# A change to a kernel

A Trainium2 kernel in Tile for eight cores. Each change is traced through the code before it is run; then its result is given, and at the end why.

## The inputs

From the reference program:

~~~python
kernel_name = 'mk_conv_seq_d2_conv_nchw256_cc1be4'
~~~

The reference program's inputs, by name, type and shape, before any split over the cores:

~~~text
x: bfloat16 [32, 256, 32, 32]
L0_conv_Wg: bfloat16 [128, 256]
L0_conv_bg: bfloat16 [128]
L0_conv_Wth: bfloat16 [128, 256]
L0_conv_bth: bfloat16 [128]
L0_conv_Wph: bfloat16 [128, 256]
L0_conv_bph: bfloat16 [128]
L0_conv_Ww: bfloat16 [256, 128]
L0_conv_bw: bfloat16 [256]
L0_conv_gamma: bfloat16 [256]
L0_conv_beta: bfloat16 [256]
L1_conv_weights: bfloat16 [256, 256, 3, 3]
L1_conv_gamma: bfloat16 [256]
L1_conv_beta: bfloat16 [256]
~~~

## The kernel

This version passes the check below.

~~~python
import math
import ml_dtypes
import numpy as np
from concourse import bass, mybir
from concourse.libnrt import (
    PhysicalAddress,
    get_dma_mask_from_physical,
    logical_to_physical_core_id,
)
BF16 = mybir.dt.bfloat16
F16 = mybir.dt.float16
F32 = mybir.dt.float32
AF = mybir.ActivationFunctionType
ALU = mybir.AluOpType
ET = mybir.EngineType
AX = mybir.AxisListType
GROUPS = [list(range(8))]
J = 4
HW = 1024
PW = 34
EPS = 1e-5
G = 4
NPIX = 32 * HW
O_X = 0
O_U = 16384
O_YP = 28672
O_ZZ = 36864
O_REC = 53248
O_P = 36864
O_TH = 69632
O_PH = 73728
O_G = 77824
O_YN = 84064
O_SGN = 90112
O_HS = 99328
O_UP = 108544
O_RAW = 117760
O_A = 127232
O_WY = 136576
O_V = 153664
O_YC = 153664
O_ZERO = 157760
def input_shard_spec():
    return {"x": (("core_a", "core_b", "hbm"), None, None, None)}
def kernel(tc, ins, outs):
    nc = tc.nc
    out = outs[0]
    x_in = ins["x"]
    eye = np.eye(128, dtype=np.float32)
    identb_d = nc.inline_tensor(eye.astype(ml_dtypes.bfloat16), name="c_identb")
    with (
        tc.sbuf_pool(name="misc", bufs=1) as misc,
        tc.sbuf_pool(name="main", bufs=1) as main,
    ):
        xall = main.tile([128, J, 2, HW], BF16, name="x", offset=O_X)
        xt = [xall[:, j] for j in range(J)]
        wsm = misc.tile([128, 3, 256], BF16, name="wsm")
        ww = misc.tile([128, 2, 128], BF16, name="ww")
        identb = misc.tile([128, 128], BF16, name="identb")
        identh = misc.tile([128, 128], F16, name="identh")
        vecb = misc.tile([128, 16], BF16, name="vecb")
        vec = misc.tile([128, 16], F32, name="vec")
        raw = [main.tile([128, 2304], BF16, name=f"raw{h}", offset=O_RAW + h * 4608) for h in range(2)]
        def xview(j):
            return x_in[j].rearrange("(k p) h w -> p k (h w)", p=128)
        nc.scalar.dma_start(out=identb[:], in_=identb_d[:, :])
        for i, n in enumerate(("L0_conv_Wth", "L0_conv_Wph")):
            nc.scalar.dma_start(out=wsm[:, i, :], in_=ins[n][:, :])
        for k in range(2):
            nc.sync.dma_start(out=xt[0][:, k, :], in_=xview(0)[:, k, :])
        nc.sync.dma_start(out=wsm[:, 2, :], in_=ins["L0_conv_Wg"][:, :])
        with nc.allow_non_contiguous_dma("small vectors"):
            nc.gpsimd.dma_start(out=vecb[:, 0:1], in_=ins["L0_conv_bth"].rearrange("(p o) -> p o", o=1))
        nc.scalar.dma_start(out=ww[:], in_=ins["L0_conv_Ww"].rearrange("(k p) c -> p k c", p=128))
        nc.sync.dma_start(out=xt[1], in_=xview(1))
        wv = ins["L1_conv_weights"].rearrange("(k p) i a b -> k p (i a b)", p=128)
        for h in range(2):
            nc.sync.dma_start(out=raw[h][:], in_=wv[h])
        nc.sync.dma_start(out=xt[2], in_=xview(2))
        nc.sync.dma_start(out=xt[3], in_=xview(3))
        with nc.allow_non_contiguous_dma("small vectors"):
            for c, n in ((4, "L0_conv_gamma"), (6, "L0_conv_beta")):
                nc.sync.dma_start(out=vecb[:, c : c + 2], in_=ins[n].rearrange("(k p) -> p k", p=128))
            for c, n in ((8, "L1_conv_gamma"), (12, "L1_conv_beta")):
                for half in range(2):
                    nc.sync.dma_start(
                        out=vecb[half * 64 : half * 64 + 64, c : c + 4], in_=ins[n].rearrange("(g p) -> p g", p=64)
                    )
        nc.vector.tensor_copy(identh[:], identb[:])
        mhalf = misc.tile([128, 2], F32, name="mhalf")
        nc.gpsimd.memset(mhalf[:], -0.5)
        st1 = misc.tile([128, 2, 9, 6], F32, name="st1")
        mv1 = misc.tile([128, 2, 2], F32, name="mv1")
        rcv1 = misc.tile([128, 8, 4], F32, name="rcv1")
        gl1 = misc.tile([128, 2, 2], F32, name="gl1")
        s1 = misc.tile([128, 2], F32, name="s1")
        t1 = misc.tile([128, 2], F32, name="t1")
        tmp1 = misc.tile([128, 2], F32, name="tmp1")
        nm1 = misc.tile([128, 2], F32, name="nm1")
        asum = misc.tile([128, 2], F32, name="asum")
        asp = misc.tile([128, 2, 2], F32, name="asp")
        asg = misc.tile([128, 4], F32, name="asg")
        en = misc.tile([128, 4], F32, name="en")
        acc = misc.tile([128, G, 15], F32, name="acc")
        nc.gpsimd.memset(acc[:], 0.0)
        rsall = misc.tile([128, J, 8, 1], F32, name="rsall")
        inr = misc.tile([128, 2], F32, name="inr")
        inrb = misc.tile([128, 2], BF16, name="inrb")
        ones = misc.tile([128, 1], BF16, name="ones")
        flag = misc.tile([1, 1], mybir.dt.int32, name="flag")
        nc.gpsimd.memset(ones[:], 1.0)
        diag = misc.tile([128, 2, 128], F16, name="diag")
        W1 = misc.tile([128, 2, 3, 64], BF16, name="W1")
        wT = misc.tile([128, 6, 128], BF16, name="wT")
        wwT = misc.tile([128, 2, 128], BF16, name="wwT")
        wyall = main.tile([128, J, 2, HW], F16, name="wy", offset=O_WY)
        wy = [wyall[:, j] for j in range(J)]
        U = main.tile([128, 2, 12, 256], BF16, name="U", offset=O_U)
        sgn = [main.tile([128, 9, 256], BF16, name=f"sgn{h}", offset=O_SGN + h * 4608) for h in range(2)]
        up = [main.tile([128, 2, 3, 256], BF16, name=f"up{h}", offset=O_UP + h * 3072) for h in range(2)]
        e02 = main.tile([128, 2, 3, 256], BF16, name="e02", offset=O_UP + 6144)
        def sign_weights(h, part):
            isl = slice(part * 128, part * 128 + 128)
            nc.scalar.activation(
                sgn[h][:, :, isl].rearrange("p t i -> p i t"),
                raw[h][:].rearrange("p (i t) -> p i t", t=9)[:, isl], AF.Sign,
            )
        def abs_weights(h, part):
            nc.vector.tensor_reduce(
                asp[:, h, part : part + 1], raw[h][:, part * 1152 : part * 1152 + 1152], AX.X, ALU.add,
                apply_absolute_value=True,
            )
            if part == 1:
                nc.vector.tensor_tensor(asum[:, h : h + 1], asp[:, h, 0:1], asp[:, h, 1:2], ALU.add)
        def prep_weights(h):
            nc.gpsimd.tensor_tensor(e02[:, h], sgn[h][:, 0:3], sgn[h][:, 6:9], ALU.add)
            nc.gpsimd.tensor_tensor(up[h][:, 0], e02[:, h], sgn[h][:, 3:6], ALU.add)
            nc.gpsimd.tensor_tensor(up[h][:, 1], e02[:, h], sgn[h][:, 3:6], ALU.subtract)
        def utrans(ps_tile, h, k, grp, eng):
            pt = ps_tile()
            for e in range(6):
                kk, kx = grp * 2 + e // 3, e % 3
                isl = slice(k * 128, (k + 1) * 128)
                if kk == 0:
                    src = sgn[h][:, kx, isl]
                elif kk == 3:
                    src = sgn[h][:, 6 + kx, isl]
                else:
                    src = up[h][:, kk - 1, kx, isl]
                nc.tensor.transpose(pt[:, e * 128 : (e + 1) * 128], src, identb[:])
            if eng is not None:
                evacuate_u(pt, h, k, grp, eng)
        def evacuate_u(pt, h, k, grp, eng):
            for half in range(2):
                e = grp * 6 + half * 3
                dst = U[:, k, e : e + 3, h * 128 : (h + 1) * 128]
                srcp = pt[:, half * 384 : half * 384 + 384].rearrange("p (e o) -> p e o", o=128)
                sc = 0.5 if half != grp else 1.0
                if eng == "v":
                    nc.vector.tensor_scalar_mul(dst, srcp, sc)
                else:
                    nc.scalar.activation(dst, srcp, AF.Copy, scale=sc)
        def w1trans(ps_tile):
            pt = ps_tile(BF16, 1024)
            for k in range(2):
                for kx in range(3):
                    e = k * 3 + kx
                    nc.tensor.transpose(
                        pt[:, e * 64 : e * 64 + 64], sgn[0][0:64, 3 + kx, k * 128 : (k + 1) * 128], identb[0:64, 0:64]
                    )
            nc.vector.tensor_copy(W1[:].rearrange("p a b c -> p (a b c)"), pt[:, :384])
        with tc.psum_pool(name="psA", bufs=1) as psA:
            def mm(dtype=F32, n=512):
                return psA.tile([128, n], dtype, name="mm", tag="mm", bufs=4)
            zero = main.tile([128, 512], BF16, name="zero", offset=O_ZERO)
            nc.vector.memset(zero[:], 0.0)
            def warm(n):
                ps = mm()
                for _ in range(n):
                    nc.tensor.matmul(ps[:], zero[:, :128], zero[:], start=True, stop=True)
            th, ph, gT, P, yn = {}, {}, {}, {}, {}
            def wtrans():
                pw = mm(BF16, 1024)
                for i in range(3):
                    for k in range(2):
                        q = i * 2 + k
                        nc.tensor.transpose(
                            pw[:, q * 128 : (q + 1) * 128], wsm[:, i, k * 128 : (k + 1) * 128], identb[:]
                        )
                nc.vector.tensor_copy(wT[:].rearrange("p a b -> p (a b)"), pw[:, :768])
            def wwtrans():
                pw = mm(BF16, 1024)
                for k in range(2):
                    nc.tensor.transpose(pw[:, k * 128 : (k + 1) * 128], ww[:, k, :], identb[:])
                nc.vector.tensor_copy(wwT[:].rearrange("p a b -> p (a b)"), pw[:, :256])
            pending = []
            def later(evacuate, wait=True):
                if wait:
                    pending.append(evacuate)
                else:
                    evacuate()
            def project(j, wi, n):
                d = ph if wi else th
                if n == 0:
                    o = (O_PH if wi else O_TH) + j % 2 * 2048
                    d[j] = main.tile([128, HW], F16, name=f"{'ph' if wi else 'th'}{j}", offset=o)
                ps = mm()
                for k in range(2):
                    nc.tensor.matmul(
                        ps[:], wT[:, wi * 2 + k, :], xt[j][:, k, n * 512 : (n + 1) * 512],
                        start=(k == 0), stop=(k == 1),
                    )
                dsl = d[j][:, n * 512 : (n + 1) * 512]
                if wi == 0 and j != 1 and j + n != 1:
                    later(lambda: nc.scalar.activation(dsl, ps[:], AF.Identity, bias=vec[:, 0:1]), j > 1)
                elif wi == 0:
                    nc.vector.tensor_scalar_add(dsl, ps[:], vec[:, 0:1])
                else:
                    nc.vector.tensor_copy(dsl, ps[:])
            def project_g(j, q):
                if q == 0:
                    gT[j] = main.tile([128, 8, 129], F16, name=f"g{j}", offset=O_G + j % 3 * 2080)
                    nc.gpsimd.memset(gT[j][:, :, 128:129], 1.0)
                ps = mm()
                for t in range(4):
                    m = q * 4 + t
                    for k in range(2):
                        nc.tensor.matmul(
                            ps[:, t * 128 : (t + 1) * 128], xt[j][:, k, m * 128 : (m + 1) * 128], wT[:, 4 + k, :],
                            start=(k == 0), stop=(k == 1),
                        )
                nc.vector.tensor_copy(
                    gT[j][:, q * 4 : q * 4 + 4, :128], ps[:].rearrange("p (t c) -> p t c", c=128)
                )
            def qkv(j):
                return [
                    lambda: project(j, 1, 0), lambda: project(j, 0, 0), lambda: project(j, 0, 1),
                    lambda: project(j, 1, 1), lambda: project_g(j, 0), lambda: project_g(j, 1),
                ]
            def ftile(j, m):
                if m == 0:
                    P[j] = main.tile([128, 8, HW], F16, name=f"P{j}", offset=O_P + (j % 2) * 16384)
                ps = psA.tile([128, HW], F32, name="f", tag="f", bufs=2)
                for n in range(2):
                    nc.tensor.matmul(
                        ps[:, n * 512 : (n + 1) * 512], ph[j][:, m * 128 : (m + 1) * 128],
                        th[j][:, n * 512 : (n + 1) * 512], start=True, stop=True,
                    )
                nc.scalar.activation(P[j][:, m, :], ps[:], AF.Exp)
            ypsum = {}
            def ytile(j, t):
                if t == 0:
                    yn[j] = main.tile([128, 8, 128], F16, name=f"yn{j}", offset=O_YN + (j % 2) * 2048)
                if t % 2 == 0 or (j == J - 1 and t == 7):
                    ypsum[j] = mm()
                ps = ypsum[j]
                o = (t % 2) * 129
                for m in range(8):
                    nc.tensor.matmul(
                        ps[:, o : o + 129], P[j][:, m, t * 128 : (t + 1) * 128], gT[j][:, m, :],
                        start=(m == 0), stop=(m == 7),
                    )
                last = j == J - 1 and t >= 6
                if t % 2 == 1 or last:
                    a = 0 if t % 2 == 0 or not last else 1
                    b = t % 2 + 1
                    v = ps[:, :258].rearrange("p (t c) -> p t c", c=129)[:, a:b]
                    tsl = slice(t - t % 2 + a, t + 1)
                    rs = rsall[:, j, tsl, :]
                    nc.vector.reciprocal(rs, v[:, :, 128:129])
                    nc.vector.tensor_tensor(
                        yn[j][:, tsl, :], v[:, :, :128], rs.broadcast_to([128, b - a, 128]), ALU.mult
                    )
            yc = {}
            def ytrans(j, n, tiles=range(4), eng="v"):
                a, b = tiles[0] * 128, tiles[-1] * 128 + 128
                pt = mm(F16, 1024)
                for t in tiles:
                    nc.tensor.transpose(pt[:, t * 128 : (t + 1) * 128], yn[j][:, n * 4 + t, :], identh[:])
                if tiles[0] == 0:
                    yc[j, n] = main.tile([128, 512], F16, name=f"yc{j}{n}", offset=O_YC + (j * 2 + n) % 4 * 1024)
                if eng == "v":
                    nc.vector.tensor_copy(yc[j, n][:, a:b], pt[:, a:b])
                else:
                    nc.scalar.copy(yc[j, n][:, a:b], pt[:, a:b])
            def wyout(j, n):
                for h in range(2):
                    ps = mm()
                    nc.tensor.matmul(ps[:], wwT[:, h, :], yc[j, n][:], start=True, stop=True)
                    nc.vector.bn_stats(st1[:, h, j * 2 + n, :], ps[:])
                    later(lambda h=h, ps=ps: nc.scalar.copy(wy[j][:, h, n * 512 : (n + 1) * 512], ps[:]))
            def fbank(dtype=F32, n=HW):
                return psA.tile([128, n], dtype, name="f", tag="f", bufs=2)
            def wyout_late(j, n, a, b):
                w = b - a
                ps = [mm()[:, :512]] if w < 512 else [fbank()[:, :512], fbank()[:, :512]]
                part = [ps[0][:, :w], ps[-1][:, 512 - w :]]
                for h in range(2):
                    nc.tensor.matmul(part[h], wwT[:, h, :], yc[j, n][:, a:b], start=True, stop=True)
                slot = 8 if a else j * 2 + n
                def stats(h):
                    nc.vector.bn_stats(st1[:, h, slot, :], part[h])
                    if w == 512:
                        nc.scalar.copy(wy[j][:, h, n * 512 : n * 512 + 512], part[h])
                    elif h == 1:
                        nc.scalar.copy(
                            wy[j][:, :, n * 512 + a : n * 512 + b], ps[0].rearrange("p (h c) -> p h c", h=2))
                return lambda: stats(0), lambda: stats(1)
            def in_range():
                r = rsall[:].rearrange("p a b c -> p (a b c)")
                junk = misc.tile([128, J * 8], BF16, name="junk")
                nc.vector.tensor_scalar(
                    junk[:], r, 1.0 / 60000.0, 0.0, ALU.is_ge, ALU.add, accum_out=inr[:, 0:1])
                nc.vector.tensor_scalar(
                    junk[:], r, 1.0 / 64.0, 0.0, ALU.is_le, ALU.add, accum_out=inr[:, 1:2])
            def count_flag(ps):
                for c in range(2):
                    nc.tensor.matmul(ps[0:1, 0:1], inrb[:, c : c + 1], ones[:], start=(c == 0), stop=(c == 1))
            def set_flag(ps):
                nc.vector.tensor_scalar(flag[:], ps[0:1, 0:1], float(2 * 128 * J * 8), None, ALU.not_equal)
            def shift1(k):
                nc.vector.scalar_tensor_tensor(
                    t1[:, k : k + 1], nm1[:, k : k + 1], s1[:, k : k + 1], vec[:, 6 + k : 7 + k], ALU.mult, ALU.add
                )
            def local_stats():
                for h in range(2):
                    nc.vector.bn_aggr(mv1[:, h, :], st1[:, h, :, :].rearrange("p a b -> p (a b)"))
                nc.vector.tensor_tensor(tmp1[:], mv1[:, :, 0], mv1[:, :, 0], ALU.mult)
                nc.vector.tensor_tensor(mv1[:, :, 1], tmp1[:], mv1[:, :, 1], ALU.add)
            def unsafe():
                return nc.values_load(flag[:], min_val=0, max_val=1) != 0
            def safe_attention(scratch, scores):
                o = 158784
                thf = main.tile([128, HW], F32, name="thf", offset=o)
                phf = main.tile([128, HW], F32, name="phf", offset=o + 4096)
                Ps = main.tile([128, HW], F16, name="Ps", offset=o + 8192)
                PT = main.tile([128, 8, 128], F16, name="PT", offset=o + 10240)
                gs = main.tile([128, 8, 128], F16, name="gs", offset=o + 12288)
                ys = main.tile([128, HW], F16, name="ys", offset=o + 14336)
                ycs = main.tile([128, 512], F16, name="ycs", offset=o + 16384)
                xs = main.tile([128, 2, HW], BF16, name="xs", offset=o + 17408)
                tht = main.tile([128, 128], F32, name="tht", offset=o + 21504)
                mx = misc.tile([128, 3], F32, name="mx")
                p0, p1 = scratch[0][:], scratch[1][:]
                p0h = p0.bitcast(F16)
                ps2 = scores[:]
                xf = xall[:].rearrange("p j k n -> p (j k n)")
                wyf = wyall[:].rearrange("p j k n -> p (j k n)")
                stf = st1[:].rearrange("p h a b -> p h (a b)")
                with tc.For_i(0, J) as j:
                    nc.vector.tensor_copy(xs[:].rearrange("p k n -> p (k n)"), xf[:, bass.ds(j * 2048, 2048)])
                    for wi, d in ((0, thf), (1, phf)):
                        for n in range(2):
                            for k in range(2):
                                nc.tensor.matmul(
                                    p0, wT[:, wi * 2 + k, :], xs[:, k, n * 512 : (n + 1) * 512],
                                    start=(k == 0), stop=(k == 1),
                                )
                            nsl = slice(n * 512, (n + 1) * 512)
                            if wi == 0:
                                nc.vector.tensor_scalar_add(d[:, nsl], p0, vec[:, 0:1])
                            else:
                                nc.vector.tensor_copy(d[:, nsl], p0)
                    for m in range(8):
                        for k in range(2):
                            nc.tensor.matmul(
                                p1[:, m % 4 * 128 : m % 4 * 128 + 128],
                                xs[:, k, m * 128 : (m + 1) * 128], wT[:, 4 + k, :],
                                start=(k == 0), stop=(k == 1),
                            )
                        if m % 4 == 3:
                            nc.vector.tensor_copy(gs[:, m - 3 : m + 1, :].rearrange("p t c -> p (t c)"), p1)
                    with tc.For_i(0, HW, 128) as t:
                        nc.vector.tensor_copy(tht[:], thf[:, bass.ds(t, 128)])
                        for n in range(2):
                            nsl = slice(n * 512, (n + 1) * 512)
                            nc.tensor.matmul(ps2[:, nsl], tht[:], phf[:, nsl], start=True, stop=True)
                        nc.vector.tensor_reduce(mx[:, 0:1], ps2, AX.X, ALU.max)
                        nc.vector.tensor_scalar_mul(mx[:, 0:1], mx[:, 0:1], -1.0)
                        nc.scalar.activation(Ps[:], ps2, AF.Exp, bias=mx[:, 0:1], accum_out=mx[:, 1:2])
                        for m in range(8):
                            nc.tensor.transpose(
                                p0h[:, m * 128 : (m + 1) * 128], Ps[:, m * 128 : (m + 1) * 128], identh[:]
                            )
                        nc.vector.tensor_copy(PT[:].rearrange("p a b -> p (a b)"), p0h)
                        for m in range(8):
                            nc.tensor.matmul(p1[:, :128], PT[:, m, :], gs[:, m, :], start=(m == 0), stop=(m == 7))
                        nc.vector.reciprocal(mx[:, 2:3], mx[:, 1:2])
                        nc.vector.tensor_scalar_mul(ys[:, bass.ds(t, 128)], p1[:, :128], mx[:, 2:3])
                    for n in range(2):
                        for t in range(4):
                            q = n * 4 + t
                            nc.tensor.transpose(
                                p0h[:, t * 128 : (t + 1) * 128], ys[:, q * 128 : (q + 1) * 128], identh[:]
                            )
                        nc.vector.tensor_copy(ycs[:], p0h[:, :512])
                        for h in range(2):
                            nc.tensor.matmul(p1, wwT[:, h, :], ycs[:], start=True, stop=True)
                            nc.vector.bn_stats(stf[:, h, bass.ds(j * 12 + n * 6, 6)], p1)
                            if n == 1:
                                nc.vector.bn_stats(st1[:, h, 7, :], p1[:, :256])
                                nc.vector.bn_stats(st1[:, h, 8, :], p1[:, 256:])
                            nc.scalar.copy(wyf[:, bass.ds(j * 2048 + (h * HW + n * 512), 512)], p1)
            with tc.manual_schedule(engines={ET.PE, ET.Activation, ET.DVE}):
                nc.scalar.activation(tmp1[:], mhalf[:], AF.Exp)
                warm(8)
                wtrans()
                warm(4)
                nc.vector.tensor_copy(vec[:, 0:1], vecb[:, 0:1])
                for piece in qkv(0)[:4]:
                    piece()
                fill = qkv(0)[4:] + [wwtrans] + qkv(1)
                for m in range(8):
                    ftile(0, m)
                    for piece in fill[: 2 if m < 2 else 1]:
                        piece()
                    fill = fill[2 if m < 2 else 1 :]
                abs_weights(0, 0)
                assert not fill
                for j in range(J - 1):
                    fill = {t: [] for t in range(8)}
                    if j + 2 < J:
                        for t, piece in zip((0, 2, 4, 5, 1, 7), qkv(j + 2)):
                            fill[t].append(piece)
                    if j > 0:
                        fill[1].append(lambda: ytrans(j - 1, 1))
                        fill[3].append(lambda: wyout(j - 1, 1))
                    fill[5].append(lambda: ytrans(j, 0))
                    fill[6].append(lambda: wyout(j, 0))
                    if j < 2:
                        fill[1].append(lambda: sign_weights(j, 0))
                        fill[5].append(lambda: sign_weights(j, 1))
                        fill[7].append(lambda: prep_weights(j))
                        fill[4].append(lambda: abs_weights(j, 1))
                    if j == 1:
                        fill[0].append(lambda: abs_weights(1, 0))
                    if j == 2:
                        for q in range(2):
                            fill[(2, 4)[q]].append(lambda q=q: utrans(lambda: mm(BF16, 1024), 0, q // 2, q % 2, "v"))
                    for t in range(8):
                        ftile(j + 1, t)
                        while pending:
                            pending.pop(0)()
                        ytile(j, t)
                        for piece in fill[t]:
                            piece()
                j = J - 1
                utrans(lambda: fbank(BF16, 2 * HW), 0, 1, 0, "s")
                ytile(j, 0)
                ytrans(j - 1, 1)
                utrans(lambda: fbank(BF16, 2 * HW), 0, 1, 1, "s")
                while pending:
                    pending.pop(0)()
                ytile(j, 1)
                w1trans(mm)
                ytile(j, 2)
                late = wyout_late(j - 1, 1, 0, 512)
                late[0]()
                ytile(j, 3)
                ytile(j, 4)
                late[1]()
                ytile(j, 5)
                ytrans(j, 0, eng="s")
                ytile(j, 6)
                ytile(j, 7)
                ytrans(j, 1, (0, 1), eng="s")
                late = wyout_late(j, 0, 0, 512)
                in_range()
                u0 = mm(BF16, 1024)
                utrans(lambda: u0, 1, 0, 0, None)
                ytrans(j, 1, (2, 3), eng="s")
                evacuate_u(u0, 1, 0, 0, "s")
                for piece in late:
                    piece()
                nc.vector.tensor_copy(inrb[:], inr[:])
                late = wyout_late(j, 1, 0, 256)
                for piece in late:
                    piece()
                late = wyout_late(j, 1, 256, 512)
                flag_ps = mm()
                count_flag(flag_ps)
                late[0]()
                set_flag(flag_ps)
                late[1]()
                utrans(lambda: fbank(BF16, 2 * HW), 1, 0, 1, "s")
                u2, u3 = mm(BF16, 1024), fbank(BF16, 2 * HW)
                utrans(lambda: u2, 1, 1, 0, None)
                utrans(lambda: u3, 1, 1, 1, None)
                local_stats()
                scratch = [mm(), mm()]
                scores = fbank()
                idle = mm()
                nc.tensor.matmul(idle[:], zero[:, :128], zero[:], start=True, stop=True)
                with tc.If(unsafe(), preferred_fallthrough_block=False):
                    safe_attention(scratch, scores)
                    local_stats()
                evacuate_u(u2, 1, 1, 0, "s")
                evacuate_u(u3, 1, 1, 1, "s")
                for _ in range(5):
                    nc.tensor.matmul(idle[:], zero[:, :128], zero[:], start=True, stop=True)
            nc.vector.tensor_copy(vec[:, 4:16], vecb[:, 4:16])
            nc.vector.tensor_scalar_mul(vec[:, 4:6], vec[:, 4:6], math.sqrt(8.0))
            nc.vector.tensor_scalar_mul(vec[:, 8:12], vec[:, 8:12], math.sqrt(NPIX))
            with tc.collective(replica_groups=GROUPS, shared_outs=[rcv1[:]], sems=48) as cc:
                inc = cc.remote_dma_broadcast_einops(
                    rcv1[:], mv1[:].rearrange("p a b -> p (a b)"), remote_sem=cc.sems[0], repeat="R p f -> S p R f"
                )
                cc.wait_inc(cc.sems[0], inc, acquire=[rcv1[:]])
            with nc.allow_non_contiguous_dma("small vectors"):
                for half in range(2):
                    for q in range(2):
                        nc.sync.dma_start(
                            out=asg[half * 64 : half * 64 + 64, q::2], in_=asum[q * 64 : q * 64 + 64, :]
                        )
            nc.gpsimd.tensor_scalar_mul(asg[:], asg[:], 1.0 / (2304.0 * math.sqrt(EPS * NPIX)))
            nc.gpsimd.tensor_tensor(asg[:], asg[:], asg[:], ALU.mult)
            with tc.manual_schedule(engines={ET.DVE}):
                nc.vector.tensor_reduce(
                    gl1[:].rearrange("p a b -> p (a b)"), rcv1[:].rearrange("p r f -> p f r"), AX.X, ALU.add
                )
                nc.vector.scalar_tensor_tensor(
                    tmp1[:], gl1[:, :, 0], -0.125, gl1[:, :, 0], ALU.mult, ALU.mult
                )
                nc.vector.tensor_tensor(tmp1[:], tmp1[:], gl1[:, :, 1], ALU.add)
                nc.vector.tensor_scalar(tmp1[:], tmp1[:], 0.0, 8.0 * EPS, ALU.max, ALU.add)
                nc.gpsimd.tensor_tensor(tmp1[:], tmp1[:], mhalf[:], ALU.pow)
                nc.vector.tensor_scalar_mul(nm1[:], gl1[:, :, 0], -0.125)
                nc.vector.tensor_copy(wwT[0:1, 0, 0:1], identb[0:1, 0:1])
                nc.vector.tensor_tensor(s1[:], tmp1[:], vec[:, 4:6], ALU.mult)
        V = {}
        at = {}
        for j in range(J):
            for k in range(2):
                o = (O_A if j < 2 else O_RAW) + (j % 2 * 2 + k) * 2336
                at[j, k] = main.tile([128, PW * PW], BF16, name=f"a{j}{k}", offset=o)
                nc.gpsimd.memset(at[j, k][:], 0.0)
        rec = [main.tile([128, 7, 512], BF16, name=f"rec{i}", offset=O_REC + i * 7168) for i in range(12)]
        zz = main.tile([128, G, J, 512], BF16, name="zz", offset=O_ZZ)
        with tc.psum_pool(name="psB", bufs=1) as psB:
            def bank():
                return psB.tile([128, 512], F32, name="M", tag="M", bufs=8)
            def aview(j, k):
                return at[j, k][:].rearrange("p (h w) -> p h w", w=PW)
            vt = {}
            def normalise(j, k):
                slot = (j * 2 + k) % 3
                if slot == 2:
                    vt[j, k] = misc.tile([128, HW], F16, name="vt", tag="vt", bufs=1)
                else:
                    o = O_YP + 4096 + slot * 2048
                    vt[j, k] = main.tile([128, HW], F16, name=f"vt{j}{k}", offset=o)
                nc.vector.tensor_scalar(
                    vt[j, k][:], wy[j][:, k, :], s1[:, k : k + 1], t1[:, k : k + 1], ALU.mult, ALU.add)
            def residual(j, k):
                z = xt[j][:, k, :]
                nc.vector.tensor_tensor(z, vt[j, k][:], z, ALU.add)
                if j > 0:
                    nc.scalar.activation(
                        aview(j, k)[:, 1:33, 1:33], z.rearrange("p (h w) -> p h w", w=32), AF.Sign)
                for half in range(2):
                    for q in range(2):
                        nc.sync.dma_start(
                            out=zz[half * 64 : half * 64 + 64, k * 2 + q, j, :],
                            in_=xt[j][q * 64 : q * 64 + 64, k, half * 512 : half * 512 + 512],
                        )
            def sign_first():
                zp = {}
                for k in range(2):
                    for n in range(2):
                        zp[k, n] = bank()
                        nc.tensor.matmul(
                            zp[k, n][:], identb[:], xt[0][:, k, n * 512 : (n + 1) * 512], start=True, stop=False)
                for k in range(2):
                    nc.vector.tensor_scalar_mul(diag[:, k, :], identh[:], s1[:, k : k + 1])
                    shift1(k)
                    for n in range(2):
                        nc.tensor.matmul(
                            zp[k, n][:], diag[:, k, :], wy[0][:, k, n * 512 : (n + 1) * 512], start=False, stop=True)
                        nc.scalar.activation(
                            aview(0, k)[:, 1 + n * 16 : 17 + n * 16, 1:33],
                            zp[k, n][:].rearrange("p (h w) -> p h w", w=32), AF.Sign, bias=t1[:, k : k + 1])
            def wino_in(j, k, c, eng):
                if j not in V:
                    V[j] = main.tile([128, 2, 4, 16, PW], BF16, name=f"V{j}", offset=O_V + j * 8704)
                a = aview(j, k)
                d = [a[:, i : i + 31 : 2, :] for i in range(4)]
                p, q, op = ((0, 2, ALU.subtract), (1, 2, ALU.add), (2, 1, ALU.subtract), (1, 3, ALU.subtract))[c]
                eng.tensor_tensor(V[j][:, k, c], d[p], d[q], op)
            def ypt(g, j):
                return main.tile([128, 512], F16, name=f"yp{g}{j}", offset=O_YP + (g % 2) * 4096 + j * 1024)
            yp = {}
            def conv_direct(g, j):
                assert g == 0
                ps = bank()
                i = 0
                for k in range(2):
                    a = aview(j, k)
                    for ky in range(3):
                        for kx in range(3):
                            w = W1[:, k, kx, :] if ky == 1 else U[:, k, (9 if ky else 0) + kx, 0:64]
                            for half in range(2):
                                nc.tensor.matmul(
                                    ps[half * 64 : half * 64 + 64, :], w,
                                    a[:, half * 16 + ky : half * 16 + ky + 16, kx : kx + 32],
                                    start=(i == 0), stop=(i == 17), tile_position=(0, 64 * half),
                                )
                            i += 1
                y = yp[g, j] = ypt(g, j)
                nc.scalar.activation(y[:], ps[:], AF.Copy, accum_out=acc[:, g, 2 * j : 2 * j + 1])
                sq = misc.tile([128, 512], F16, name="sq", tag="sq", bufs=1)
                nc.scalar.activation(sq[:], ps[:], AF.Square, accum_out=acc[:, g, 8 + j : 9 + j])
            M, c1 = {}, {}
            def conv_pe(g, j):
                for pair in ((1, 2), (0, 3)):
                    ps = bank()
                    for o, kk in enumerate(pair):
                        M[g, j, kk] = ps[:, o * 256 : o * 256 + 256]
                        i = 0
                        for k in range(2):
                            for kx in range(3):
                                for half in range(2):
                                    nc.tensor.matmul(
                                        ps[half * 64 : half * 64 + 64, o * 256 : o * 256 + 256],
                                        U[:, k, kk * 3 + kx, g * 64 : g * 64 + 64],
                                        V[j][:, k, kk, half * 8 : half * 8 + 8, kx : kx + 32],
                                        start=(i == 0), stop=(i == 5), tile_position=(0, 64 * half),
                                    )
                                i += 1
                    if pair == (1, 2):
                        c1[g, j] = misc.tile([128, 512], F16, name="c1", tag="c1", bufs=3)
                        nc.scalar.copy(c1[g, j][:], ps[:])
            def conv_out(g, j):
                c = c1[g, j]
                ca = misc.tile([128, 512], F16, name="ca", tag="ca", bufs=1)
                y = yp[g, j] = ypt(g, j)
                yv = y[:].rearrange("p (t r w) -> p t r w", r=2, w=32)
                def r8(ap):
                    return ap.rearrange("p (t w) -> p t w", w=32)
                nc.vector.tensor_tensor(ca[:, :256], c[:, :256], c[:, 256:], ALU.add)
                nc.vector.tensor_tensor(ca[:, 256:], c[:, :256], c[:, 256:], ALU.subtract)
                nc.vector.scalar_tensor_tensor(
                    yv[:, :, 0, :], r8(ca[:, :256]), 0.0, r8(M[g, j, 0]), ALU.add, ALU.add,
                    accum_out=acc[:, g, 2 * j : 2 * j + 1],
                )
                nc.vector.scalar_tensor_tensor(
                    yv[:, :, 1, :], r8(ca[:, 256:]), 0.0, r8(M[g, j, 3]), ALU.add, ALU.subtract,
                    accum_out=acc[:, g, 2 * j + 1 : 2 * j + 2],
                )
                if j == (0 if g else J - 1):
                    sqv = misc.tile([128, 8, 32], F16, name="sqv", tag="sqv", bufs=1)
                    nc.vector.scalar_tensor_tensor(
                        sqv[:], yv[:, :, 1, :], 1.0, yv[:, :, 1, :], ALU.mult, ALU.mult, accum_out=acc[:, g, 14:15])
                    sq = misc.tile([128, 256], F16, name="sq", tag="sqh", bufs=1)
                    nc.scalar.activation(
                        sq[:].rearrange("p (t w) -> p t w", w=32), yv[:, :, 0, :], AF.Square,
                        accum_out=acc[:, g, 8 + j : 9 + j])
                else:
                    sq = misc.tile([128, 512], F16, name="sq", tag="sq", bufs=1)
                    nc.scalar.activation(sq[:], y[:], AF.Square, accum_out=acc[:, g, 8 + j : 9 + j])
            phase = tc.manual_schedule(engines={ET.PE, ET.Activation, ET.DVE, ET.Pool})
            phase.__enter__()
            def wino_all(j):
                for k in range(2):
                    wino_in(j, k, 3, nc.gpsimd)
                for c in (1, 2, 0):
                    for k in range(2):
                        wino_in(j, k, c, nc.vector)
            sign_first()
            halves = [(j, k) for j in range(1, J) for k in range(2)]
            normalise(*halves[0])
            for i in range(4):
                normalise(*halves[i + 1])
                residual(*halves[i])
            nc.vector.reciprocal(en[:], asg[:])
            for d in range(2):
                nc.gpsimd.tensor_scalar_mul(acc[:, :, 12 + d], en[:], 1.0 / 32)
            residual(3, 0)
            conv_direct(0, 0)
            wino_all(1)
            normalise(3, 1)
            residual(3, 1)
            conv_pe(0, 1)
            wino_all(2)
            conv_pe(0, 2)
            wino_all(3)
            for c in (3, 0):
                for k in range(2):
                    wino_in(0, k, c, nc.gpsimd)
            conv_out(0, 1)
            conv_pe(0, 3)
            conv_out(0, 2)
            conv_out(0, 3)
            normalise(0, 0)
            residual(0, 0)
            order = [1, 2, 3, 0]
            for g in range(G):
                rcv2 = misc.tile([128, 2, 8, 15], F32, name=f"rcv2{g}")
                gl2 = misc.tile([128, 2], F32, name=f"gl2{g}")
                tm2 = misc.tile([128, 2], F32, name=f"tm2{g}")
                s2 = misc.tile([128, 1], F32, name=f"s2{g}")
                t2 = misc.tile([128, 1], F32, name=f"t2{g}")
                slots = [(g * 4 + j) % 12 for j in range(J)]
                with tc.collective(
                    replica_groups=GROUPS, shared_outs=[rcv2[:]], sems=1, stream="stats"
                ) as cc:
                    inc = 0
                    for dst in range(2):
                        for src in range(2):
                            inc += cc.remote_dma_broadcast_einops(
                                rcv2[dst * 64 : dst * 64 + 64, src], acc[src * 64 : src * 64 + 64, g, :],
                                remote_sem=cc.sems[0], repeat="R p f -> S p R f",
                            )
                    cc.wait_inc(cc.sems[0], inc, acquire=[rcv2[:]])
                with tc.collective(
                    replica_groups=GROUPS, shared_outs=[rec[s][:] for s in slots], sems=2 * J + 2, stream=f"ship{g % 2}",
                    alternate_barrier_sems=True,
                ) as cc:
                    if g + 1 < G:
                        conv_pe(g + 1, order[0])
                    nc.vector.tensor_reduce(
                        gl2[:, 0:1], rcv2[:, :, :, 0:8].rearrange("p a r f -> p (a r) f"), AX.XY, ALU.add
                    )
                    nc.vector.tensor_reduce(
                        gl2[:, 1:2], rcv2[:, :, :, 8:15].rearrange("p a r f -> p (a r) f"), AX.XY, ALU.add
                    )
                    nc.vector.scalar_tensor_tensor(
                        tm2[:, 1:2], gl2[:, 0:1], -1.0 / NPIX, gl2[:, 0:1], ALU.mult, ALU.mult
                    )
                    nc.vector.tensor_scalar(
                        tm2[:, 1:2], tm2[:, 1:2], gl2[:, 1:2], en[:, g : g + 1], ALU.add, ALU.max)
                    nc.gpsimd.tensor_tensor(tm2[:, 1:2], tm2[:, 1:2], mhalf[:, 0:1], ALU.pow)
                    nc.vector.tensor_scalar_mul(tm2[:, 0:1], gl2[:, 0:1], -1.0 / NPIX)
                    nc.vector.tensor_tensor(s2[:], tm2[:, 1:2], vec[:, 8 + g : 9 + g], ALU.mult)
                    nc.vector.scalar_tensor_tensor(
                        t2[:], tm2[:, 0:1], s2[:], vec[:, 12 + g : 13 + g], ALU.mult, ALU.add
                    )
                    for j in order:
                        vb = misc.tile([128, 512], BF16, name="vb", tag="vb", bufs=3)
                        if j % 2 == 1:
                            nc.vector.tensor_scalar(vb[:], yp[g, j][:], s2[:], t2[:], ALU.mult, ALU.add)
                        else:
                            nc.scalar.activation(vb[:], yp[g, j][:], AF.Identity, bias=t2[:], scale=s2[:])
                        o = zz[:, g, j, :]
                        nc.vector.tensor_tensor(o, vb[:], o, ALU.add)
                    ship(tc, cc, out, zz, rec, slots, g, order)
                if g == 0:
                    normalise(0, 1)
                    residual(0, 1)
                    for c in (1, 2):
                        for k in range(2):
                            wino_in(0, k, c, nc.vector)
                if g + 1 < G:
                    for i in range(J):
                        if i + 1 < J:
                            conv_pe(g + 1, order[i + 1])
                        conv_out(g + 1, order[i])
            phase.__exit__(None, None, None)
def ship(tc, cc, out, zz, rec, slots, g, order):
    nc = tc.nc
    csl = slice(g * 64, (g + 1) * 64)
    for arm in tc.SwitchCoreId([ET.Pool, ET.SP], n=128):
        r = arm.logical % 8
        base = arm.logical - r
        phys = [logical_to_physical_core_id(base + q, arm.node_id_4) for q in range(8)]
        masks = [None] + [get_dma_mask_from_physical(phys[q], phys[0]) for q in range(1, 8)]
        bits = [0] + [m.bit_count() for m in masks[1:]]
        near = [q for q in range(1, 8) if bits[q] == 16]
        far = [q for q in range(1, 8) if bits[q] != 16]
        if r == 0:
            cc.wait_entry_barrier(synchronizes=[])
            ov = out.rearrange("(r j) c a b -> j c r (a b)", j=J)
            for j in order:
                eng = nc.sync if j in order[:2] else nc.gpsimd
                eng.dma_start(
                    out=ov[j, csl, 0].rearrange("c (h n) -> h c n", h=2),
                    in_=zz[:, g, j],
                )
            for j in order:
                for q, ranks in enumerate((near, far)):
                    assert ranks == list(range(ranks[0], ranks[-1] + 1))
                    rsl = slice(ranks[0] - 1, ranks[-1])
                    dst = rec[slots[j]][:, rsl]
                    cc.wait_inc(cc.sems[2 * j + q], sum(bits[a] for a in ranks), acquire=[dst])
                    for half in range(2):
                        nc.sync.dma_start(
                            out=ov[j, csl, ranks[0] : ranks[-1] + 1, half * 512 : half * 512 + 512],
                            in_=rec[slots[j]][half * 64 : half * 64 + 64, rsl],
                        )
        else:
            pa = PhysicalAddress.from_phys(phys[0], node_id=arm.node_id_4)
            for j in order:
                cc.remote_dma(
                    rec[slots[j]][:, r - 1, :], zz[:, g, j, :],
                    remote_sem=cc.sems[2 * j + (r in far)], pid=pa.pnc, routing_id=pa.rid,
                    dma_engine_mask=masks[r], local_sem=cc.sems[2 * J + (r in far)],
                )
            cc.wait_inc(
                cc.sems[2 * J + (r in far)], J * bits[r], acquire_for_writing=[zz[:, g]],
                block_collective=(g == G - 1),
            )
~~~

## The check

Each version is built for the chip and then run in the instruction-level simulator with its race detector on. The run must end, and the outputs must be finite and agree with the reference within bounds. A version can fail by a data race, a semaphore race, a deadlock, NaN or inf, wrong values, a read of memory that it has not written, or a refusal by the build. The simulator fills memory that was never written with NaN and refuses most reads of bytes that still belong to an earlier tile. Tile gives a tile its slot at its first write; tiles of one tag take their slots in the order in which the code first writes them, while other ready work may be reordered; a deadlock over slots is found when the kernel is built.

## Change 1, to the kernel above

~~~diff
--- before.py
+++ after.py
@@ -110,12 +110,12 @@
         flag = misc.tile([1, 1], mybir.dt.int32, name="flag")
         nc.gpsimd.memset(ones[:], 1.0)
         diag = misc.tile([128, 2, 128], F16, name="diag")
-        W1 = misc.tile([128, 2, 3, 64], BF16, name="W1")
+        W1 = misc.tile([128, 3, 2, 64], BF16, name="W1")
         wT = misc.tile([128, 6, 128], BF16, name="wT")
         wwT = misc.tile([128, 2, 128], BF16, name="wwT")
         wyall = main.tile([128, J, 2, HW], F16, name="wy", offset=O_WY)
         wy = [wyall[:, j] for j in range(J)]
-        U = main.tile([128, 2, 12, 256], BF16, name="U", offset=O_U)
+        U = main.tile([128, 12, 2, 256], BF16, name="U", offset=O_U)
         sgn = [main.tile([128, 9, 256], BF16, name=f"sgn{h}", offset=O_SGN + h * 4608) for h in range(2)]
         up = [main.tile([128, 2, 3, 256], BF16, name=f"up{h}", offset=O_UP + h * 3072) for h in range(2)]
         e02 = main.tile([128, 2, 3, 256], BF16, name="e02", offset=O_UP + 6144)
@@ -136,39 +136,18 @@
             nc.gpsimd.tensor_tensor(e02[:, h], sgn[h][:, 0:3], sgn[h][:, 6:9], ALU.add)
             nc.gpsimd.tensor_tensor(up[h][:, 0], e02[:, h], sgn[h][:, 3:6], ALU.add)
             nc.gpsimd.tensor_tensor(up[h][:, 1], e02[:, h], sgn[h][:, 3:6], ALU.subtract)
-        def utrans(ps_tile, h, k, grp, eng):
-            pt = ps_tile()
-            for e in range(6):
-                kk, kx = grp * 2 + e // 3, e % 3
-                isl = slice(k * 128, (k + 1) * 128)
-                if kk == 0:
-                    src = sgn[h][:, kx, isl]
-                elif kk == 3:
-                    src = sgn[h][:, 6 + kx, isl]
-                else:
-                    src = up[h][:, kk - 1, kx, isl]
-                nc.tensor.transpose(pt[:, e * 128 : (e + 1) * 128], src, identb[:])
-            if eng is not None:
-                evacuate_u(pt, h, k, grp, eng)
-        def evacuate_u(pt, h, k, grp, eng):
-            for half in range(2):
-                e = grp * 6 + half * 3
-                dst = U[:, k, e : e + 3, h * 128 : (h + 1) * 128]
-                srcp = pt[:, half * 384 : half * 384 + 384].rearrange("p (e o) -> p e o", o=128)
-                sc = 0.5 if half != grp else 1.0
-                if eng == "v":
-                    nc.vector.tensor_scalar_mul(dst, srcp, sc)
-                else:
-                    nc.scalar.activation(dst, srcp, AF.Copy, scale=sc)
-        def w1trans(ps_tile):
-            pt = ps_tile(BF16, 1024)
-            for k in range(2):
-                for kx in range(3):
-                    e = k * 3 + kx
-                    nc.tensor.transpose(
-                        pt[:, e * 64 : e * 64 + 64], sgn[0][0:64, 3 + kx, k * 128 : (k + 1) * 128], identb[0:64, 0:64]
-                    )
-            nc.vector.tensor_copy(W1[:].rearrange("p a b c -> p (a b c)"), pt[:, :384])
+        def utrans(h, parts):
+            for kk in parts:
+                src = up[h][:, kk - 1] if kk in (1, 2) else sgn[h][:, kk * 2 : kk * 2 + 3, :]
+                nc.sync.dma_start_transpose(
+                    out=U[:, kk * 3 : kk * 3 + 3].rearrange("p e k o -> p (e k) o")[:, :, h * 128 : h * 128 + 128],
+                    in_=src.rearrange("p e i -> p (e i)"),
+                )
+        def w1trans():
+            nc.sync.dma_start_transpose(
+                out=W1[:].rearrange("p e k o -> p (e k) o"),
+                in_=sgn[0][0:64, 3:6, :].rearrange("p e i -> p (e i)"),
+            )
         with tc.psum_pool(name="psA", bufs=1) as psA:
             def mm(dtype=F32, n=512):
                 return psA.tile([128, n], dtype, name="mm", tag="mm", bufs=4)
@@ -274,11 +253,17 @@
             yc = {}
             def ytrans(j, n, tiles=range(4), eng="v"):
                 a, b = tiles[0] * 128, tiles[-1] * 128 + 128
+                if tiles[0] == 0:
+                    yc[j, n] = main.tile([128, 512], F16, name=f"yc{j}{n}", offset=O_YC + (j * 2 + n) % 4 * 1024)
+                if eng == "d":
+                    nc.sync.dma_start_transpose(
+                        out=yc[j, n][:].rearrange("p (t q) -> p t q", t=4),
+                        in_=yn[j][:, n * 4 : n * 4 + 4, :].rearrange("p t c -> p (t c)"),
+                    )
+                    return
                 pt = mm(F16, 1024)
                 for t in tiles:
                     nc.tensor.transpose(pt[:, t * 128 : (t + 1) * 128], yn[j][:, n * 4 + t, :], identh[:])
-                if tiles[0] == 0:
-                    yc[j, n] = main.tile([128, 512], F16, name=f"yc{j}{n}", offset=O_YC + (j * 2 + n) % 4 * 1024)
                 if eng == "v":
                     nc.vector.tensor_copy(yc[j, n][:, a:b], pt[:, a:b])
                 else:
@@ -423,20 +408,21 @@
                         for t, piece in zip((0, 2, 4, 5, 1, 7), qkv(j + 2)):
                             fill[t].append(piece)
                     if j > 0:
-                        fill[1].append(lambda: ytrans(j - 1, 1))
                         fill[3].append(lambda: wyout(j - 1, 1))
-                    fill[5].append(lambda: ytrans(j, 0))
-                    fill[6].append(lambda: wyout(j, 0))
+                    fill[3].append(lambda: ytrans(j, 0, eng="d"))
+                    fill[7].append(lambda: wyout(j, 0))
+                    if j < 2:
+                        fill[7].insert(0, lambda: ytrans(j, 1, eng="d"))
                     if j < 2:
                         fill[1].append(lambda: sign_weights(j, 0))
                         fill[5].append(lambda: sign_weights(j, 1))
                         fill[7].append(lambda: prep_weights(j))
+                        fill[7].append(lambda: utrans(j, (0, 3, 1, 2)))
+                        if j == 0:
+                            fill[7].append(w1trans)
                         fill[4].append(lambda: abs_weights(j, 1))
                     if j == 1:
                         fill[0].append(lambda: abs_weights(1, 0))
-                    if j == 2:
-                        for q in range(2):
-                            fill[(2, 4)[q]].append(lambda q=q: utrans(lambda: mm(BF16, 1024), 0, q // 2, q % 2, "v"))
                     for t in range(8):
                         ftile(j + 1, t)
                         while pending:
@@ -445,14 +431,11 @@
                         for piece in fill[t]:
                             piece()
                 j = J - 1
-                utrans(lambda: fbank(BF16, 2 * HW), 0, 1, 0, "s")
                 ytile(j, 0)
                 ytrans(j - 1, 1)
-                utrans(lambda: fbank(BF16, 2 * HW), 0, 1, 1, "s")
                 while pending:
                     pending.pop(0)()
                 ytile(j, 1)
-                w1trans(mm)
                 ytile(j, 2)
                 late = wyout_late(j - 1, 1, 0, 512)
                 late[0]()
@@ -466,10 +449,7 @@
                 ytrans(j, 1, (0, 1), eng="s")
                 late = wyout_late(j, 0, 0, 512)
                 in_range()
-                u0 = mm(BF16, 1024)
-                utrans(lambda: u0, 1, 0, 0, None)
                 ytrans(j, 1, (2, 3), eng="s")
-                evacuate_u(u0, 1, 0, 0, "s")
                 for piece in late:
                     piece()
                 nc.vector.tensor_copy(inrb[:], inr[:])
@@ -482,10 +462,6 @@
                 late[0]()
                 set_flag(flag_ps)
                 late[1]()
-                utrans(lambda: fbank(BF16, 2 * HW), 1, 0, 1, "s")
-                u2, u3 = mm(BF16, 1024), fbank(BF16, 2 * HW)
-                utrans(lambda: u2, 1, 1, 0, None)
-                utrans(lambda: u3, 1, 1, 1, None)
                 local_stats()
                 scratch = [mm(), mm()]
                 scores = fbank()
@@ -494,8 +470,6 @@
                 with tc.If(unsafe(), preferred_fallthrough_block=False):
                     safe_attention(scratch, scores)
                     local_stats()
-                evacuate_u(u2, 1, 1, 0, "s")
-                evacuate_u(u3, 1, 1, 1, "s")
                 for _ in range(5):
                     nc.tensor.matmul(idle[:], zero[:, :128], zero[:], start=True, stop=True)
             nc.vector.tensor_copy(vec[:, 4:16], vecb[:, 4:16])
@@ -597,7 +571,7 @@
                     a = aview(j, k)
                     for ky in range(3):
                         for kx in range(3):
-                            w = W1[:, k, kx, :] if ky == 1 else U[:, k, (9 if ky else 0) + kx, 0:64]
+                            w = W1[:, kx, k, :] if ky == 1 else U[:, (9 if ky else 0) + kx, k, 0:64]
                             for half in range(2):
                                 nc.tensor.matmul(
                                     ps[half * 64 : half * 64 + 64, :], w,
@@ -621,14 +595,14 @@
                                 for half in range(2):
                                     nc.tensor.matmul(
                                         ps[half * 64 : half * 64 + 64, o * 256 : o * 256 + 256],
-                                        U[:, k, kk * 3 + kx, g * 64 : g * 64 + 64],
+                                        U[:, kk * 3 + kx, k, g * 64 : g * 64 + 64],
                                         V[j][:, k, kk, half * 8 : half * 8 + 8, kx : kx + 32],
                                         start=(i == 0), stop=(i == 5), tile_position=(0, 64 * half),
                                     )
                                 i += 1
                     if pair == (1, 2):
                         c1[g, j] = misc.tile([128, 512], F16, name="c1", tag="c1", bufs=3)
-                        nc.scalar.copy(c1[g, j][:], ps[:])
+                        nc.scalar.activation(c1[g, j][:], ps[:], AF.Copy, scale=0.5)
             def conv_out(g, j):
                 c = c1[g, j]
                 ca = misc.tile([128, 512], F16, name="ca", tag="ca", bufs=1)
~~~

### Trace

1. The hunks, in order.
   - `W1` becomes [128, 3, 2, 64] and `U` becomes [128, 12, 2, 256]; the byte sizes are unchanged.
   - `utrans` and `w1trans` become `nc.sync.dma_start_transpose` calls from `sgn`/`up` to `U`/`W1`; `evacuate_u` goes.
   - `ytrans` gets an `eng == "d"` arm (`yn` to `yc` by DMA), and the `yc` tile call moves up.
   - The fill schedule: `ytrans(j, 0)` goes to t=3, `wyout(j, 0)` to t=7, `ytrans(j, 1)` to t=7 for j<2, and `utrans`/`w1trans` to t=7.
   - In the tail, every `utrans`, `w1trans`, `u0`, `u2`, `u3` and `evacuate_u` goes; this touches tags `mm` and `f`.
   - `conv_direct` and `conv_pe` index the new layouts; the `c1` copy becomes `AF.Copy, scale=0.5`.

2. Layout and space. `U` is 12·2·256·2 = 12288 bytes from `O_U` = 16384, ending at 28672 = `O_YP` as before. `W1` stays at 768 bytes per partition. No space grows.

3. Do the transposes put each weight where the conv reads it? For kk=0 the source is `sgn[h][:, kk * 2 : kk * 2 + 3, :]`, taps 0:3; for kk=3 it is 6:9. These match the old `kx` and `6 + kx`. For kk=1 and 2 it is `up[h][:, kk - 1]`. The input flattens to [128, 768] with column (e·2+k)·128+i. The output is `U[:, kk*3:kk*3+3]` as [128, 6, 256] cut to [128, 6, 128], indexed [i, e·2+k, o]. The block index agrees, since 256 input channels are two blocks of 128. The e and k strides, 512 and 256 elements, merge into one step of 256. `U[:, kk * 3 + kx, k, g * 64 : ...]` then reads tap kx, block k, output channel o. The parts (0, 3, 1, 2) write e = 0..2, 9..11, 3..5 and 6..8, for h=0 at j=0 and h=1 at j=1, so all of `U` is covered.

4. `W1`: the input is `sgn[0][0:64, 3:6, :]`, [64, 768], and the output is [128, 6, 64]. The reader takes `W1[:, kx, k, :]`, block kx·2+k. These agree.

5. Is the 0.5 factor kept? Before, `sc = 0.5 if half != grp` hit grp 0 half 1 (kk=1) and grp 1 half 0 (kk=2) only. The sums of three signs are odd integers up to 3 in size, exact in BF16 with or without the half. Pair (1, 2) alone goes to `c1`, now with `scale=0.5`; a power of two on FP32 PSUM before the F16 rounding gives the same values. `M[g, j, 0]` and `M[g, j, 3]` stay unscaled, and `conv_direct` uses taps 0..2 and 9..11 and `W1`, all unscaled. No factor is lost or doubled.

6. Operand legality. The Trainium skill's DMA page asks for the SP or ACT queue, an SBUF destination, 2-byte data, partitions in multiples of 16 and 32-byte alignment. The queue is `nc.sync`; BF16 and F16 are 2-byte; the partitions are 128 or 64; the `U` offsets are multiples of 256 bytes, the `yc` offsets multiples of 1024. Whether the builder takes a three-dimensional output against a two-dimensional input is not in the printed lines; the element counts match: 128·768, 64·768 and 128·512.

7. The same page warns of two transposing streams in flight at once. All the new transposes issue from `nc.sync`, one stream. Collectives use remote DMAs, but the first `cc` comes after the attention phase, and Tile serialises transposes against remote sends.

8. `ytrans(j, n, "d")`: the input [q, t·128+c] goes to [c, t, q], so `yc[c, t*128+q]`, the old result. Are the `yn` tiles written first? `ytile(j, 3)` runs before `fill[3]`, and its DVE multiply fills tiles 2 and 3; t=1 filled 0 and 1. `ytrans(j, 1)` sits at the head of `fill[7]`, after `ytile(j, 7)`. Issue order would not suffice for DVE to DMA, but Tile tracks these accesses and adds the waits.

9. Does every `yc` exist before its reader? j=0: `yc[0,0]` at t=3, `wyout(0,0)` at t=7, `yc[0,1]` at t=7. j=1: `wyout(0,1)` at t=3. j=2: `wyout(1,1)` at t=3, `ytrans(2,0)` at t=3, `wyout(2,0)` at t=7; `ytrans(2,1)` remains in the tail with the PE route before `wyout_late(2, 1, ...)`. For j=3, `ytrans(3, 1, (0, 1))` creates the tile and `(2, 3)` reuses it, since the tile call is still guarded by `tiles[0] == 0`. The slots (j·2+n)%4: `yc[2,0]` reuses slot 0 of `yc[0,0]`, whose matmuls were issued two rounds before.

10. Late binding: lambdas such as `utrans(j, ...)` run inside the same j iteration, so j is right. `w1trans` is appended only at j=0, after `sign_weights(0, 1)` at t=5.

11. Can tag `mm` (4 slots) lock up? At `fill[7]`, j=1: `project_g(3, 1)` takes one and DVE frees it; `wyout(1, 0)` takes two, held by `pending`. The next t=0 runs `ftile(2, 0)` (tag `f`), then pops `pending` before `ytile(2, 0)` asks for one. At the end of j=2, `wyout(2, 0)` holds two; the tail runs `ytile(3, 0)` (third, held until t=1) and `ytrans(2, 1)` (fourth, freed by a DVE copy that waits only on PE). Then `pending` empties. The peak is exactly four, and no releaser is behind its waiter on an in-order engine. At t=3, `wyout(j-1, 1)` takes two after `ytile(j, 3)` has evacuated its bank.

12. Tag `f` (2 slots): `wyout_late(2, 1)` takes both, `late[1]()` reads the second before `wyout_late(3, 0)` takes both again; its `late` pieces run before `scores`. `idle` plus two `scratch` tiles is three of four. The removals only lower demand.

13. Can the SP queue close a cycle? `utrans(0)` waits on Pool's `prep_weights(0)`, which waits on ACT signs from t=1 and t=5. Later, `yn[2]` waits for the DMA read of `yn[0]`, queued earlier. Every wait points back in program order.

14. Later tenants: `rec` for g=1 covers 81920 to 110592, over `sgn` and part of `up`; its release must wait for the transposes that read them. Those are tracked accessors, and the convs before it need the `U` they produce.

15. Weighing: values, coverage, slots and waits all close. The riskiest new access is the strided `U` write by transposing DMA; the `rearrange("p e k o -> p (e k) o")` slice gives it a matching block order. What remains is a builder rule on the blocked output shape, which is unseen. The forecast is a pass, with refusal by the build as the main alternative.

Verdict before the run: it passes the check (chance of passing: 77 in 100).

### Result

The version passed the check.

## Why change 1 passed

A near version read memory that it had not written, or went out of bounds:

~~~text
concourse.bass_interp.WorkerFailure: Worker process crashed during simulation: 1 (exit code 1), 2 (exit code 1), 3 (exit code 1), 4 (exit code 1), 5 (exit code 1), 6 (exit code 1), 7 (exit code 1), 8 (exit code 1)
Worker 1 raised RuntimeError: Attempt to read data for sbuf tensor asum_139 (id: 24) accessed memory that's partially uninitialized
(The other workers' errors are in this exception's `raised`, and on stderr.)
~~~

From that version to this one:

~~~diff
--- before.py
+++ after.py
@@ -419,6 +419,6 @@
                         fill[7].append(lambda: prep_weights(j))
                         fill[7].append(lambda: utrans(j, (0, 3, 1, 2)))
-                    if j == 0:
-                        fill[7].append(w1trans)
+                        if j == 0:
+                            fill[7].append(w1trans)
                         fill[4].append(lambda: abs_weights(j, 1))
                     if j == 1:
~~~

The easiest place to break is the filling of the `fill` lists, where `w1trans` gets a condition of its own just above `abs_weights(j, 1)`. In the passing version `if j == 0:` stands inside `if j < 2:` and holds only `fill[7].append(w1trans)`. The next line, `fill[4].append(lambda: abs_weights(j, 1))`, is back in the body of `if j < 2:`, so it runs for j = 0 and j = 1.

In the near version `if j == 0:` stood one level further out. The unchanged `abs_weights(j, 1)` line, at its old indentation, then became part of that block. `abs_weights(1, 1)` was never queued. Only `part == 1` writes `asum[:, h : h + 1]`, so column 0 was written and column 1 never was. The DMA into `asg` reads `asum[q * 64 : q * 64 + 64, :]`, both columns. That fits the message, which names `asum_139` as "partially uninitialized"; the reading instruction is not named, but this DMA is the only reader of `asum` in the code. The rule comes from the message and the stated check: a DMA's read of SBUF bytes never written, as here, is refused.

The new weight path also holds: block e·2+k of each DMA transpose matches `U[:, kk * 3 + kx, k, ...]`, and `scale=0.5` on `c1` replaces the removed factor. Behaviour on a chip: not run.

The trace in hindsight. Two details are false, and neither bears on the verdict. Step 6 calls the `yc` offsets multiples of 1024, but `O_YC` = 153664 is 150·1024 + 64, so they are multiples of 64 only, which still meets the 32-byte alignment. Step 11 names `ftile(2, 0)` after the j=1 round, but that round is followed by `ftile(3, 0)`, then the `pending` pops and `ytile(2, 0)`; the slot count is the same. Steps 3 to 5 carry the forecast: tap and block order, coverage of `U` by both halves, and the 0.5 moved to `c1`. Steps 9 and 11 account for the moved `yc` tiles and the four `mm` slots.

The trace misses the place the near version exposes. Step 10 notes that `w1trans` is queued only at j = 0, but does not ask what the new `if j == 0:` encloses, nor whether `abs_weights(1, 1)` still writes column 1 of `asum`.

Step 6 left open whether the builder takes the three-dimensional output; the pass settles that for the build and the simulator. Step 7's serialisation and step 14's release of overlapped tiles rest on Tile's tracking, not on printed waits.

To carry over. When a change adds a condition among lines that fill a Python schedule, check which following unchanged lines fall inside it, and list for each loop trip which calls still run and which buffer columns they write before a whole-tile read.
